# A change to a kernel

A Trainium2 kernel in raw Bass. Each change is traced through the code before it is run; then its result is given, and at the end why.

## The inputs

From the reference program:

~~~python
kernel_name = 'mk_conv_seq_d4_conv_nchw256_r2_39f99b'
~~~

The reference program's inputs, by name, type and shape:

~~~text
x: float32 [32, 128, 32, 32]
L0_conv_weight: float32 [4, 4, 32]
L0_conv_bias: float32 [4, 32]
L1_conv_ln_w: float32 [128]
L1_conv_ln_b: float32 [128]
L1_conv_W_in: float32 [512, 128]
L1_conv_conv_w: float32 [256, 4]
L1_conv_conv_b: float32 [256]
L1_conv_W_x: float32 [40, 256]
L1_conv_W_dt: float32 [256, 8]
L1_conv_b_dt: float32 [256]
L1_conv_A_log: float32 [256, 16]
L1_conv_Dp: float32 [256]
L1_conv_W_out: float32 [128, 256]
L2_conv_Wq: float32 [128, 128]
L2_conv_bq: float32 [128]
L2_conv_Wk: float32 [128, 128]
L2_conv_bk: float32 [128]
L2_conv_Wv: float32 [128, 128]
L2_conv_bv: float32 [128]
L2_conv_gamma: float32 [1]
L3_conv_theta_w: float32 [64, 128]
L3_conv_phi_w: float32 [64, 128]
L3_conv_conv_w: float32 [128, 128]
L3_conv_gamma: float32 [128]
L3_conv_beta: float32 [128]
~~~

## The kernel

This version passes the check below. Parts that the changes do not touch are left out, as marked.

~~~python
from contextlib import ExitStack
import concourse.bass as bass
from concourse import mybir
NB, C, HH, WW = 32, 128, 32, 32
L = HH * WW
F = C // 4
DI = 2 * C
NH = DI // C
NS = 16
KC = 4
DR = C // 16
CH = 512
NCH = L // CH
BCR = 2 * NS
NROW = 3 * BCR
TB = L // 128
HD = C // 2
STEPS = NCH * NS
TILES = TB
GT = 2
NG = 2 * TILES // GT
GL = GT * 128
EPS0, EPS_LN, EPS_BN = 1e-5, 1e-5, 1e-5
def build(nc, x, w0, b0, ln_w, ln_b, w_in, conv_w, conv_b, w_x, w_dt, b_dt, a_log, dp, w_out,
          w_q, b_q, w_k, b_k, w_v, b_v, gam, th_w, ph_w, cv_w, bn_g, bn_b, out):
    fp32, bf16 = mybir.dt.float32, mybir.dt.bfloat16
    ALU = mybir.AluOpType
    ACT = mybir.ActivationFunctionType
    AX = mybir.AxisListType.X
    ctx = ExitStack()
    with ctx:
        def sb(name, shape, dt=fp32):
            return ctx.enter_context(nc.sbuf_tensor(name, shape, dt))
        def pb(name, shape):
            return ctx.enter_context(nc.psum_tensor(name, shape, fp32))
        def sem(name):
            return ctx.enter_context(nc.semaphore(name))
        x2_dram = nc.dram_tensor("x2_scratch", [NB, C, L], fp32).ap()
        f_dram = nc.dram_tensor("f_scratch", [NB, C, L], fp32).ap()
        ident = sb("ident", [128, 128])
        mask32 = sb("mask32", [128, 32])
        sel = sb("sel", [128, BCR, 128], bf16)
        cent = sb("cent", [128, 128])
        avg = sb("avg", [128, 128])
        m0 = sb("m0", [128, 128])
# ... lines 46 to 88 left out
        bc = sb("bc", [128, L], bf16)
        mid = sb("mid", [128, CH], bf16)
        da = sb("da", [128, 2, NH, CH])
        dbu = sb("dbu", [128, 2, NH, CH])
        hs = sb("hs", [128, 2, NH, CH])
        hlast = sb("hlast", [128, NS, NH])
        cs = sb("cs", [128, 2, CH])
        pa = sb("pa", [128, 2, NH, CH])
        pc = sb("pc", [128, NH, CH])
        x1 = sb("x1", [128, L])
        x1g = sb("x1g", [128, L])
        qa = sb("qa", [128, L])
        ka = sb("ka", [128, L])
# ... lines 102 to 114 left out
        SLOTS = len(fbuf)
        ROUNDS = NB // (2 * SLOTS)
        psE = pb("psE", [128, 2, CH])
        psY = pb("psY", [128, NH, CH])
        psR = pb("psR", [128, CH])
        psT = pb("psT", [128, 2, CH])
        psA = pb("psA", [128, CH])
        def flat(t):
            return t[:, :, :].rearrange("p a n -> p (a n)")
        def split(t):
            return flat(t).rearrange("p (j n) -> p j n", j=TB)
        S = {}
        def s(name):
            if name not in S:
                S[name] = sem(name)
            return S[name]
        for name in ("weights_in", "consts_made", "setup_chain", "mean0", "stats_chain", "stats_act",
                     "st_centred", "st_turned", "st_copied", "st_gram",
                     "x_in", "xr_in0", "xr_in1", "x2_out", "f_out", "fin_chain", "fin_act", "pe_setup",
                     "fscaled", "fsum"):
            s(name)
        for k in range(4):
            s(f"xl{k}")
        for k in range(SLOTS):
            s(f"fl{k}")
            s(f"out{k}")
        PER = dict(
            cent_mm=NCH, xcen_ok=NCH, sq_ok=NCH, var_mm=NCH, lnv_ok=NCH, rs_ok=NCH, xn_ok=NCH,
            xi_mm=2 * NCH, xi_ok=2 * NCH, tap0=2 * NCH, conv=2 * (KC - 1) * NCH, z_mm=2 * NCH, z_ok=2 * NCH, xc_ok=2 * NCH,
            dbl_mm=NCH, dt_ok=NCH, hi_ok=NCH, r1_ok=NCH, midb_ok=NCH, mid_ok=NCH, r2_ok=NCH, low_ok=NCH,
            dpre_mm=2 * NCH, sp_abs=2 * NCH, sp_relu=2 * NCH, sp_exp=2 * NCH, sp_ln=2 * NCH,
            delta_ok=2 * NCH, du_ok=2 * NCH,
            b_mm=STEPS, c_mm=STEPS, dbu_ok=STEPS, c_ok=STEPS, da_ok=2 * STEPS, h_ok=2 * STEPS,
            hlast_ok=NS, prod=STEPS, pair=STEPS // 2, pair_mm=STEPS // 2, g_ok=NCH,
            x1_mm=NCH, x1_ok=NCH, x1g_ok=NCH,
            q_mm=1, k_mm=2, v_mm=2, q_ok=1, k_ok=2, v_ok=2,
            e_mm=16, nm_ok=16, p_ok=16, turn=32, pt_ok=32, rinv_ok=16, pn_ok=16, av_mm=NG,
            out_ok=NG, bn_ok=NG // 2,
        )
        for name in PER:
            s(name)
        def wait(eng, name, b, k):
            value = b * PER[name] + k
            if isinstance(value, int) and value <= 0:
                return
            eng.wait_ge(S[name], value)
        def at(eng, name, value):
            if isinstance(value, int) and value <= 0:
                return
            eng.wait_ge(S[name], value)
        PARAMS = [
# ... lines 166 to 176 left out
        TILE_AT = [6, 7, 11, 12, 13, 14, 15, 16]
        TILE_STEP = {16 * m + TILE_AT[t]: (m, t) for m in range(2) for t in range(TILES)}
        LATE = 4
        AT_C, AT_X, AT_Z, AT_P = 2, 5, 9, 11
        AT_R, AT_Q, AT_V = 3, 4, 6
        def cols(c):
            return slice(c * CH, (c + 1) * CH)
        mark = {}
        with nc.Block() as block:
            @block.gpsimd
            def _(pool):
                n = [0]
                def link(ins):
                    n[0] += 1
                    ins.then_inc(S["consts_made"], 1)
                    pool.wait_ge(S["consts_made"], n[0])
                link(pool.memset(ident[:, :], 0.0))
                link(pool.affine_select(out=ident[:, :], in_=ident[:, :], compare_op=ALU.not_equal, fill=1.0,
# ... lines 195 to 204 left out
                def front(fb, fc, r):
                    h = {AT_P + 3: 0, AT_P + 4: 1}.get(r)
                    if h is not None:
                        i = 2 * fc + h + 1
                        wait(pool, "sp_relu", fb, i)
                        wait(pool, "sp_ln", fb, i)
                        pool.tensor_tensor(delta[:, h, cols(fc)], delta[:, h, cols(fc)], sp_l[:, h, :], ALU.add
                                           ).then_inc(S["delta_ok"], 1)
                        wait(pool, "delta_ok", fb, i)
                        wait(pool, "xc_ok", fb, i)
                        wait(pool, "x1_mm", fb - 1, fc + 1)
                        pool.tensor_tensor(du[:, h, cols(fc)], delta[:, h, cols(fc)], xc[:, h, cols(fc)], ALU.mult
                                           ).then_inc(S["du_ok"], 1)
                def products(b, k):
                    pair, sl = k // 2, k % 2
                    wait(pool, "h_ok", b, 2 * k + 2)
                    wait(pool, "c_ok", b, k + 1)
                    c_all = cs[:, sl, :].unsqueeze(1).to_broadcast([128, NH, CH])
                    if k % 2 == 0:
                        wait(pool, "pair_mm", b, pair - 1)
                        pool.tensor_tensor(pa[:, pair % 2, :, :], hs[:, sl, :, :], c_all, ALU.mult
                                           ).then_inc(S["prod"], 1)
                    else:
                        wait(pool, "pair", b, pair)
                        pool.tensor_tensor(pc[:, :, :], hs[:, sl, :, :], c_all, ALU.mult
                                           ).then_inc(S["prod"], 1)
                    if k < NS:
                        pool.tensor_copy(hlast[:, k, :], hs[:, sl, :, CH - 1]).then_inc(S["hlast_ok"], 1)
                    if k % 2 == 1:
                        wait(pool, "prod", b, k + 1)
                        pool.tensor_tensor(pa[:, pair % 2, :, :], pa[:, pair % 2, :, :], pc[:, :, :], ALU.add
                                           ).then_inc(S["pair"], 1)
                def image(b, scan, more):
                    for c in range(NCH):
                        for r in range(NS):
                            if c == 0 and scan:
                                front(b, 1, r)
                            if c == 1 and more:
                                front(b + 1, 0, r)
                            if scan:
                                products(b, NS * c + r)
# ... lines 246 to 253 left out
            def _(dve):
# ... lines 255 to 259 left out
                def link(ins, name="stats_chain"):
                    n[0] += 1
                    ins.then_inc(S[name], 1)
                    dve.wait_ge(S[name], n[0])
# ... lines 264 to 272 left out
                def stat(m):
                    for q in range(2):
                        at(dve, "st_turned", 2 * m + q + 1)
                        at(dve, "st_gram", 2 * m + q - 1)
                        dve.tensor_copy(turned[q], psT[:, q, :]).then_inc(S["st_copied"], 1)
# ... lines 278 to 292 left out
                def cov(i, j):
                    return q0[:, 5 * i + j:5 * i + j + 1]
                def mean(i):
                    return q0[:, 5 * i + 4:5 * i + 5]
                def low(i, j):
                    return q0[:, 20 + 4 * i + j:21 + 4 * i + j]
                def inv(i, j):
                    return q0[:, 36 + 4 * i + j:37 + 4 * i + j]
                def mix(k, i):
                    return q0[:, 52 + 4 * k + i:53 + 4 * k + i]
# ... lines 303 to 350 left out
                def front(fb, fc, r):
# ... lines 352 to 358 left out
                    if r == AT_Z + 2:
                        wait(dve, "r1_ok", fb, fc + 1)
                        dve.tensor_copy(mid[2 * BCR:NROW, :], rem[2 * BCR:NROW, 0, :]).then_inc(S["mid_ok"], 1)
                    if r == AT_Z + 3:
                        wait(dve, "mid_ok", fb, fc + 1)
                        dve.tensor_tensor(rem[2 * BCR:NROW, 1, :], rem[2 * BCR:NROW, 0, :], mid[2 * BCR:NROW, :],
                                          ALU.subtract).then_inc(S["r2_ok"], 1)
                    if r == AT_Z + 4:
                        wait(dve, "r2_ok", fb, fc + 1)
                        dve.tensor_copy(bc[2 * BCR:NROW, cols(fc)], rem[2 * BCR:NROW, 1, :]).then_inc(S["low_ok"], 1)
                def normed(fb, fc):
                    wait(dve, "rs_ok", fb, fc + 1)
                    wait(dve, "xcen_ok", fb, fc + 1)
                    dve.tensor_tensor(xn[:, :], xcen[:, :], rstd[:, :], ALU.mult).then_inc(S["xn_ok"], 1)
                def rows(fb, fc):
                    wait(dve, "dbl_mm", fb, fc + 1)
                    dve.tensor_copy(dts[NROW:NROW + DR, :], psE[NROW:NROW + DR, 0, :]).then_inc(S["dt_ok"], 1)
                    wait(dve, "hi_ok", fb, fc + 1)
                    dve.tensor_tensor(rem[0:NROW, 0, :], psE[0:NROW, 0, :], bc[0:NROW, cols(fc)], ALU.subtract
                                      ).then_inc(S["r1_ok"], 1)
                def inputs(b, k):
                    ch, sl = k // NS, k % 2
                    wait(dve, "b_mm", b, k + 1)
                    if k % NS == 0:
                        wait(dve, "du_ok", b, NH * (ch + 1))
                    wait(dve, "h_ok", b, 2 * (k - 1))
                    dve.tensor_tensor(dbu[:, sl, :, :], psR[:, :].unsqueeze(1).to_broadcast([128, NH, CH]),
                                      du[:, :, cols(ch)], ALU.mult).then_inc(S["dbu_ok"], 1)
                def scans(b, k):
                    ch, n_ = divmod(k, NS)
                    sl = k % 2
                    wait(dve, "prod", b, k - 1)
                    wait(dve, "hlast_ok", b, min(k - 1, NS))
                    if ch:
                        wait(dve, "hlast_ok", b, n_ + 1)
                    wait(dve, "dbu_ok", b, k + 1)
                    for h in range(NH):
                        wait(dve, "da_ok", b, 2 * k + h + 1)
                        dve.tensor_tensor_scan(hs[:, sl, h, :], da[:, sl, h, :], dbu[:, sl, h, :],
                                               hlast[:, n_, h:h + 1] if ch else 0.0, ALU.mult, ALU.add
                                               ).then_inc(S["h_ok"], 1)
                def gate(b, ch):
                    wait(dve, "pair_mm", b, NS // 2 * (ch + 1))
                    dve.tensor_tensor(g[:, :, cols(ch)], psY[:, :, :], sz[:, :, cols(ch)], ALU.mult
                                      ).then_inc(S["g_ok"], 1)
                def normalise(a, o):
                    if o - 1 in TILE_STEP:
                        m, t = TILE_STEP[o - 1]
                        i = TILES * m + t
                        sl = i % 2
                        wait(dve, "p_ok", a, i + 1)
                        dve.reciprocal(rinv[:, sl:sl + 1], rsum[:, sl:sl + 1]).then_inc(S["rinv_ok"], 1)
                        wait(dve, "rinv_ok", a, i + 1)
                        dve.tensor_scalar(p[:, sl, :], p[:, sl, :], rinv[:, sl:sl + 1], None, ALU.mult
                                          ).then_inc(S["pn_ok"], 1)
                def query(a):
                    wait(dve, "q_mm", a, 1)
                    dve.tensor_scalar(qa[:, :], flat(psE), c_bq, None, ALU.add).then_inc(S["q_ok"], 1)
                def row_max(a, o):
                    if o in TILE_STEP:
                        m, t = TILE_STEP[o]
                        i = TILES * m + t
                        wait(dve, "e_mm", a, i + 1)
                        wait(dve, "p_ok", a, i - 1)
                        dve.tensor_reduce(nm[:, i % 2:i % 2 + 1], flat(psE), AX, ALU.max, negate=True
                                          ).then_inc(S["nm_ok"], 1)
# ... lines 425 to 444 left out
                def image(b, scan, more, att, late):
                    for c in range(NCH):
                        for r in range(NS):
                            k = NS * c + r
                            now = [(b - 1, k)] if att else []
                            if late and k < LATE:
                                now.append((b - 2, 2 * NS + k))
                            if scan:
                                inputs(b, k)
                            front_of = (b, 1) if c == 0 and scan else (b + 1, 0) if c == 1 and more else None
                            if front_of and r == AT_C + 3:
                                normed(*front_of)
                            if front_of and r == AT_Z + 2:
                                rows(*front_of)
                            for a, o in now:
                                normalise(a, o)
                            if att and k == 2:
                                gate(b - 1, 1)
                            if scan and k == NS + 2:
                                gate(b, 0)
                            if front_of and r == AT_Z:
                                front(*front_of, r)
                            if scan:
                                scans(b, k)
                            if att and k == AT_Q + 1:
                                query(b - 1)
                            if front_of and r != AT_Z:
                                front(*front_of, r)
                            for a, o in now:
                                row_max(a, o)
                                attended(a, o)
# ... lines 476 to 497 left out
                def fin(i):
                    for k in range(SLOTS):
                        at(dve, "fscaled", i * SLOTS + k + 1)
                        dve.tensor_tensor(fbuf[k], fbuf[k], xbuf[k], ALU.add).then_inc(S["fsum"], 1)
# ... lines 502 to 505 left out
            def _(act):
# ... lines 507 to 511 left out
                def centre(i, k):
                    n = i * 4 + k
                    at(act, f"xl{k}", (i + 1) * 16)
                    at(act, "st_turned", 2 * (n - 1))
                    act.activation(centred[k % 2][:, :], slots[k][:, :], ACT.Identity, bias=c_nshift,
                                   accum_out=sums[:, bass.ds(n, 1)]).then_inc(S["st_centred"], 1)
# ... lines 518 to 526 left out
                def front(fb, fc, r):
# ... lines 528 to 532 left out
                    if r == AT_C + 2:
                        wait(act, "var_mm", fb, fc + 1)
                        act.activation(lnv[:, :], psE[:, 0, :], ACT.Ln, bias=c_v).then_inc(S["lnv_ok"], 1)
                        wait(act, "lnv_ok", fb, fc + 1)
                        act.activation(rstd[:, :], lnv[:, :], ACT.Exp, scale=-0.5).then_inc(S["rs_ok"], 1)
# ... lines 538 to 549 left out
                    if r == AT_Z:
                        for h in range(NH):
                            wait(act, "conv", fb, (KC - 1) * (NH * fc + h + 1))
                            act.activation(xc[:, h, cols(fc)], xc[:, h, cols(fc)], ACT.Silu).then_inc(S["xc_ok"], 1)
                        for h in range(NH):
                            wait(act, "z_mm", fb, 2 * fc + h + 1)
                            act.activation(sz[:, h, cols(fc)], psT[:, h, :], ACT.Silu, bias=c_wb[:, NH + h:NH + h + 1]
                                           ).then_inc(S["z_ok"], 1)
                    if r == AT_Z + 1:
                        wait(act, "dbl_mm", fb, fc + 1)
                        act.activation(bc[0:NROW, cols(fc)], psE[0:NROW, 0, :], ACT.Copy).then_inc(S["hi_ok"], 1)
                        act.preload_act_table_set("natural_log_exp_and_others")
                    if r in (AT_P, AT_P + 1):
                        h = r - AT_P
                        wait(act, "dpre_mm", fb, 2 * fc + h + 1)
                        act.activation(sp_e[:, h, :], psT[:, h, :], ACT.Abs, bias=c_bdt[:, h:h + 1]
                                       ).then_inc(S["sp_abs"], 1)
                        act.activation(delta[:, h, cols(fc)], psT[:, h, :], ACT.Relu, bias=c_bdt[:, h:h + 1]
# ... lines 568 to 574 left out
                def middle(fb, fc):
                    wait(act, "r1_ok", fb, fc + 1)
                    act.activation(bc[BCR:2 * BCR, cols(fc)], rem[BCR:2 * BCR, 0, :], ACT.Copy).then_inc(S["midb_ok"], 1)
                def decay(b, k):
                    ch, n = divmod(k, NS)
                    for h in range(NH):
                        if n == 0:
                            wait(act, "delta_ok", b, NH * ch + h + 1)
                        wait(act, "h_ok", b, 2 * (k - 2) + h + 1)
                        act.activation(da[:, k % 2, h, :], delta[:, h, cols(ch)], ACT.Exp,
                                       scale=neg_a[:, h, n:n + 1]).then_inc(S["da_ok"], 1)
                def c_row(b, k):
                    wait(act, "c_mm", b, k + 1)
                    wait(act, "prod", b, k - 1)
                    act.activation(cs[:, k % 2, :], psR[:, :], ACT.Copy).then_inc(S["c_ok"], 1)
                def turned_out(a, o):
                    if o - 1 in TILE_STEP:
                        m, t = TILE_STEP[o - 1]
                        i = TILES * m + t
                        for q in range(2):
                            wait(act, "turn", a, 2 * i + q + 1)
                            if t % GT == 0:
                                wait(act, "av_mm", a, i // GT - 1)
                            act.activation(pt[:, i // GT % 2, 4 * q:4 * q + 4, 128 * (t % GT):128 * (t % GT) + 128],
                                           psT[:, q, :].rearrange("p (j i) -> p j i", j=4), ACT.Copy
                                           ).then_inc(S["pt_ok"], 1)
                def key(a, m):
                    wait(act, "k_mm", a, m + 1)
                    if m == 0:
                        act.activation(ka[:, :], flat(psT), ACT.Identity, bias=c_bk).then_inc(S["k_ok"], 1)
                    else:
                        act.activation(ka[:, :], flat(psT), ACT.Copy).then_inc(S["k_ok"], 1)
                def value(a, m):
                    wait(act, "v_mm", a, m + 1)
                    act.activation(va[:, :, :], split(psT), ACT.Copy).then_inc(S["v_ok"], 1)
                def residual(b, ch):
                    wait(act, "x1_mm", b, ch + 1)
                    act.activation(x1[:, cols(ch)], psE[:, 1, :], ACT.Identity, bias=c_c0).then_inc(S["x1_ok"], 1)
                    wait(act, "out_ok", b - 1, NG // 4 * (ch + 1))
                    act.activation(x1g[:, cols(ch)], psE[:, 1, :], ACT.Identity, bias=c_c0g).then_inc(S["x1g_ok"], 1)
                def numer(a, o):
                    if o in TILE_STEP:
                        m, t = TILE_STEP[o]
                        i = TILES * m + t
                        wait(act, "nm_ok", a, i + 1)
                        wait(act, "turn", a, 2 * (i - 1))
                        act.activation(p[:, i % 2, :], flat(psE), ACT.Exp, bias=nm[:, i % 2:i % 2 + 1],
                                       accum_out=rsum[:, i % 2:i % 2 + 1]).then_inc(S["p_ok"], 1)
                BEFORE_DECAY = (AT_C + 2, AT_Z + 1, AT_P + 1)
                def image(b, scan, more, att, late):
                    for c in range(NCH):
                        for r in range(NS):
                            k = NS * c + r
                            now = [(b - 1, k)] if att else []
                            if late and k < LATE:
                                now.append((b - 2, 2 * NS + k))
                            front_of = (b, 1) if c == 0 and scan else (b + 1, 0) if c == 1 and more else None
                            if att and r == AT_Q + 1:
                                key(b - 1, c)
                            if scan:
                                c_row(b, k)
                            if att and r == AT_V + 1:
                                value(b - 1, c)
                            for a, o in now:
                                if r == 1:
                                    turned_out(a, o)
                            if front_of and r in BEFORE_DECAY:
                                front(*front_of, r)
                            if scan and (k < STEPS - 1 or more):
                                decay(*((b, k + 1) if k < STEPS - 1 else (b + 1, 0)))
                            if att and k == AT_R:
                                residual(b - 1, 1)
                            if scan and k == NS + AT_R:
                                residual(b, 0)
                            if front_of and r not in BEFORE_DECAY and r != AT_P:
                                front(*front_of, r)
                            if front_of and r == AT_Z + 2:
                                middle(*front_of)
                            for a, o in now:
                                if r != 1:
                                    turned_out(a, o)
                            for a, o in now:
                                numer(a, o)
                            if front_of and r == AT_P:
                                front(*front_of, r)
# ... lines 660 to 674 left out
                def images(dram, i, k):
                    return dram[bass.ds(2 * (i * SLOTS + k), 2), :, :].rearrange("a c l -> c a l")
                def fin(i):
                    for k in range(SLOTS):
                        at(act, f"fl{k}", 32 * (i + 1))
                        act.activation(fbuf[k], fbuf[k], ACT.Identity, bias=c_t, scale=c_s).then_inc(S["fscaled"], 1)
                        if k:
                            store(i, k - 1)
                    store(i, SLOTS - 1)
                def store(i, k):
                    at(act, "fsum", i * SLOTS + k + 1)
                    act.dma_start(images(out, i, k), fbuf[k]).then_inc(S[f"out{k}"], 16)
# ... lines 687 to 690 left out
            def _(pe):
                def mm(dst, lhsT, rhs, start=True, stop=True):
                    return pe.matmul(dst, lhsT, rhs, start=start, stop=stop)
                def wide(dst, lhsT, rhs, rows=128):
                    for c in range(NCH):
                        last = mm(dst[0:rows, c, :], lhsT, rhs[:, c * CH:(c + 1) * CH])
                    return last
# ... lines 698 to 702 left out
                def st_turn(m, k, q):
                    at(pe, "st_centred", m + 1)
                    at(pe, "st_copied", 2 * (m - 1) + q + 1)
                    for j in range(4):
                        last = pe.transpose(psT[:, q, 128 * j:128 * j + 128],
                                            centred[k][:, (4 * q + j) * 128:(4 * q + j + 1) * 128], ident[:, :])
                    last.then_inc(S["st_turned"], 1)
                def st_gram(m, q, start=False, stop=False):
                    at(pe, "st_copied", 2 * m + q + 1)
                    for j in range(4):
                        blk = turned[q][:, 128 * j:128 * j + 128]
                        last = mm(psR[:, 0:128], blk, blk, start=start and j == 0, stop=stop and j == 3)
                    last.then_inc(S["st_gram"], 1)
                def stat(m, k, start=False):
                    for q in range(2):
                        st_turn(m + 1, 1 - k, q)
                        st_gram(m, q, start=start and q == 0)
# ... lines 720 to 736 left out
                pe.transpose(psY[:, 1, 0:128], m0[:, :], ident[:, :])
                mm(psY[:, 0, 0:1], m0[:, :], c_mean).then_inc(S["pe_setup"], 1)
                pe.wait_ge(S["stats_chain"], mark["m0_rows"])
                mm(psT[:, 0, 0:128], m0_rows[:, :], cent[:, :])
                mm(psT[:, 1, 0:1], cent[:, :], c_c0).then_inc(S["pe_setup"], 1)
                pe.wait_ge(S["stats_chain"], mark["m0_done"])
                def front(what, fb, fc, att):
                    if what == "centre":
                        at(pe, "x_in", 16 * (fb + 1))
                        wait(pe, "sp_relu", fb, 2 * fc)
                        if att:
                            wait(pe, "pt_ok", *att["turned7"])
                        mm(psT[:, 0, :], m0c[:, :], xin[:, cols(fc)]).then_inc(S["cent_mm"], 1)
                    if what == "gates":
                        if att:
# ... lines 752 to 754 left out
                        for h in range(NH):
                            mm(psT[:, h, :], w_in_t[:, DI + C * h:DI + C * h + C], xn[:, :]).then_inc(S["z_mm"], 1)
                    if what == "steps":
                        wait(pe, "dt_ok", fb, fc + 1)
                        wait(pe, "z_ok", fb, 2 * fc + 2)
                        for h in range(NH):
                            mm(psT[:, h, :], w_dt_t[NROW:NROW + DR, C * h:C * h + C], dts[NROW:NROW + DR, :]
                               ).then_inc(S["dpre_mm"], 1)
                    if what == "variance":
                        wait(pe, "sq_ok", fb, fc + 1)
                        if att:
                            wait(pe, "p_ok", *att["tile7"])
                        mm(psE[:, 0, :], avg[:, :], sq[:, :]).then_inc(S["var_mm"], 1)
                    if what == "inner":
                        wait(pe, "xn_ok", fb, fc + 1)
                        if att:
                            wait(pe, "k_ok", *att["k"])
                        for h in range(NH):
                            mm(psT[:, h, :], w_in_t[:, C * h:C * h + C], xn[:, :]).then_inc(S["xi_mm"], 1)
                    if what == "rows":
                        wait(pe, "xc_ok", fb, 2 * fc + 2)
                        if att:
                            wait(pe, "p_ok", *att["tile1"])
                        for h in range(NH):
                            last = mm(psE[0:NROW + DR, 0, :], w_x_t[:, h, :], xc[:, h, cols(fc)],
                                      start=(h == 0), stop=(h == NH - 1))
                        last.then_inc(S["dbl_mm"], 1)
                def b_row(b, k):
                    ch, n_ = divmod(k, NS)
                    if n_ == 0:
                        wait(pe, "low_ok", b, ch + 1)
                        wait(pe, "midb_ok", b, ch + 1)
                    wait(pe, "c_ok", b, k)
                    mm(psR[:, :], sel[0:NROW, n_, :], bc[0:NROW, cols(ch)]).then_inc(S["b_mm"], 1)
                def c_row(b, k):
                    ch, n_ = divmod(k, NS)
                    wait(pe, "dbu_ok", b, k + 1)
                    mm(psR[:, :], sel[0:NROW, NS + n_, :], bc[0:NROW, cols(ch)]).then_inc(S["c_mm"], 1)
                def sum_states(b, k):
                    pr, h = k // 2 - 1, k % 2
                    ch, q = divmod(pr, NS // 2)
                    if q == 0 and h == 0:
                        wait(pe, "g_ok", b, ch)
                    wait(pe, "pair", b, pr + 1)
                    last = mm(psY[:, h, :], ident[:, :], pa[:, pr % 2, h, :], start=(q == 0), stop=(q == NS // 2 - 1))
                    if h == 1:
                        last.then_inc(S["pair_mm"], 1)
                def skip_term(b, ch, h):
                    wait(pe, "xc_ok", b, NH * ch + h + 1)
                    mm(psY[:, h, :], dp_diag[:, h, :], xc[:, h, cols(ch)], start=False, stop=False)
                def residual(b, ch, front, late):
                    wait(pe, "g_ok", b, ch + 1)
                    at(pe, f"xr_in{ch}", 16 * (b + 1))
                    if late:
                        wait(pe, "p_ok", *late)
                    mm(psE[:, 1, :], m0[:, :], xres[:, cols(ch)], stop=False)
                    for h in range(NH):
                        last = mm(psE[:, 1, :], w_out_t[:, h, :], g[:, h, cols(ch)], start=False, stop=(h == NH - 1))
                    last.then_inc(S["x1_mm"], 1)
                def energy(a, m, t, front, scan):
# ... lines 815 to 818 left out
                        wait(pe, "k_ok", a, m + 1)
                        if m == 1 and front:
                            wait(pe, "lnv_ok", front[0], front[1] + 1)
                        if m == 1 and scan:
                            wait(pe, "x1g_ok", a + 1, 1)
                    if t == 2 and front:
                        for name in ("hi_ok", "dt_ok", "r1_ok"):
                            wait(pe, name, front[0], front[1] + 1)
                    wait(pe, "p_ok", a, i)
                    for c in range(NCH):
                        last = mm(psE[:, c, :], queries[:, 128 * t:128 * t + 128], ka[:, cols(c)])
                    last.then_inc(S["e_mm"], 1)
                def turn(a, m, t, front):
# ... lines 832 to 843 left out
                def values(a, m, t, half):
                    i = (TILES * m + t) // GT
                    if half == 0:
                        wait(pe, "out_ok", a, i)
                    wait(pe, "pt_ok", a, 2 * GT * (i + 1) - 1 + half)
                    for j in range(TB // 2 * half, TB // 2 * (half + 1)):
                        last = mm(psA[:, 0:GL], va[:, j, :], pt[:, i % 2, j, :], start=(j == 0), stop=(j == TB - 1))
                    if half:
                        last.then_inc(S["av_mm"], 1)
                def project(a, m, c, front, other):
# ... lines 854 to 864 left out
                    if m == 0:
                        if c == 0 and front:
                            wait(pe, "lnv_ok", front[0], front[1] + 1)
                        if c == 1:
                            wait(pe, "x1g_ok", a, NCH)
                        last = mm(psE[:, c, :], w_q_t[:, :], x1[:, cols(c)])
                        if c == NCH - 1:
                            last.then_inc(S["q_mm"], 1)
                def project_values(a, m, front):
                    if front:
                        wait(pe, "xi_ok", front[0], 2 * front[1] + 2)
                    wait(pe, "k_ok", a, m + 1)
                    src, w = ((x1, w_v_t), (x2, cv_t))[m]
                    for j in range(TB):
                        last = mm(split(psT)[:, j, :], src[:, 128 * j:128 * j + 128], w[:, :])
                    last.then_inc(S["v_mm"], 1)
                ORDER = [
# ... lines 882 to 898 left out
                FRONT = ("centre", "variance", "inner", "gates", "rows", "steps")
                def image(b, scan, more, att, late):
                    for c in range(NCH):
                        if c == 0:
                            front_of = (b, 1) if scan else None
                            old = (b - 2, 1) if late else None
                        else:
                            front_of = (b + 1, 0) if more else None
                            old = (b - 1, 0) if att else None
                        beside = {}
                        if old:
                            beside.update(turned7=(old[0], 16 * old[1] + 16), tile7=(old[0], 8 * old[1] + 8))
                        if att:
                            beside.update(k=(b - 1, c + 1), turned1=(b - 1, 16 * c + 4), tile1=(b - 1, 8 * c + 2))
                        for r in range(NS):
                            k = NS * c + r
                            now = [(b - 1, k)] if att else []
                            if late and k < LATE:
                                now.append((b - 2, 2 * NS + k))
                            need = beside if (old if r in (AT_C, AT_R) else att) else None
                            def work(names):
                                for what in names.split():
                                    if what in FRONT:
                                        if front_of:
                                            front(what, *front_of, need)
                                    elif what == "add":
                                        if scan and k >= 2:
                                            sum_states(b, k)
                                        elif att and k < 2:
                                            sum_states(b - 1, STEPS + k)
                                    elif what in ("skip0", "skip1"):
                                        if scan:
                                            skip_term(b, c, int(what == "skip1"))
                                    elif what == "residual":
                                        if att and c == 0:
                                            residual(b - 1, 1, front_of, (b - 2, 16) if late else None)
                                        if scan and c == 1:
                                            residual(b, 0, front_of, (b - 1, 8) if att else None)
                                    elif what in ("project0", "project1"):
                                        if att:
                                            project(b - 1, c, int(what == "project1"), front_of, late if c == 0 else scan)
                                    elif what == "project_values":
                                        if att:
                                            project_values(b - 1, c, front_of)
                                    for a, o in now:
                                        if what == "energy" and o in TILE_STEP:
                                            energy(a, *TILE_STEP[o], front_of, scan)
                                        if what == "turn" and o - 1 in TILE_STEP:
                                            turn(a, *TILE_STEP[o - 1], front_of)
                                        for half in range(2):
                                            last_tile = o - 2 - (half if what == "weigh" else 0)
                                            if (what == "weigh" or what == "weigh_rest" and half) and last_tile in TILE_STEP and TILE_STEP[last_tile][1] % GT == GT - 1:
                                                values(a, *TILE_STEP[last_tile], half)
                            before, between, after = ORDER[r]
                            work(before)
                            if scan:
                                c_row(b, k)
                            work(between)
                            if scan and (k < STEPS - 1 or more):
                                b_row(*((b, k + 1) if k < STEPS - 1 else (b + 1, 0)))
                            work(after)
                for what in FRONT:
                    front(what, 0, 0, None)
# ... lines 962 to 970 left out
            def _(sp):
                for dst, src in PARAMS:
                    sp.dma_start(dst, src).then_inc(S["weights_in"], 16)
                def load_stat(i, k):
                    at(sp, "st_centred", i * 4 + k - 3)
                    sp.dma_start(slots[k][:, :], x[bass.ds(i * 4 + k, 1), :, :].rearrange("a c l -> c (a l)")
                                 ).then_inc(S[f"xl{k}"], 16)
# ... lines 978 to 982 left out
                at(sp, "st_centred", NB)
                def load_x(b):
                    sp.dma_start(xin[:, :], x[bass.ds(b, 1), :, :].rearrange("a c l -> c (a l)")).then_inc(S["x_in"], 16)
                def load_residual(b, c):
                    sp.dma_start(xres[:, cols(c)], x[bass.ds(b, 1), :, cols(c)].rearrange("a c l -> c (a l)")
                                 ).then_inc(S[f"xr_in{c}"], 16)
                def image(b, scan, more, att, late):
                    if late:
                        wait(sp, "bn_ok", b - 2, NG // 2)
                        sp.dma_start(f_dram[bass.ds(b - 2, 1), :, :].rearrange("a c l -> c (a l)"), fa[:, :]
                                     ).then_inc(S["f_out"], 16)
                    if att and scan:
                        wait(sp, "x1_mm", b - 1, 2)
                        load_residual(b, 1)
                    if more:
                        wait(sp, "cent_mm", b, 2)
                        load_x(b + 1)
                    if scan:
                        wait(sp, "x1_mm", b, 1)
                        if more:
                            load_residual(b + 1, 0)
                    if att:
                        wait(sp, "out_ok", b - 1, NG // 2)
                        sp.dma_start(x2_dram[bass.ds(b - 1, 1), :, :].rearrange("a c l -> c (a l)"), x2[:, :]
                                     ).then_inc(S["x2_out"], 16)
                def images(dram, i, k):
                    return dram[bass.ds(2 * (i * SLOTS + k), 2), :, :].rearrange("a c l -> c a l")
                def load_fin(i):
                    for k in range(SLOTS):
                        at(sp, f"out{k}", 16 * i)
                        sp.dma_start(fbuf[k], images(f_dram, i, k)).then_inc(S[f"fl{k}"], 16)
                        sp.dma_start(xbuf[k], images(x2_dram, i, k)).then_inc(S[f"fl{k}"], 16)
                load_x(0)
                load_residual(0, 0)
                load_residual(0, 1)
                image(0, True, True, False, False)
                image(1, True, True, True, False)
                with sp.Fori(2, NB - 1) as b:
                    image(b, True, True, True, True)
                image(NB - 1, True, False, True, True)
                wait(sp, "x1_mm", NB, 0)
                at(sp, "f_out", 16 * 2 * SLOTS)
                at(sp, "x2_out", 16 * 2 * SLOTS)
# ... lines 1026 to 1034 left out
def kernel(x, L0_conv_weight, L0_conv_bias, L1_conv_ln_w, L1_conv_ln_b, L1_conv_W_in, L1_conv_conv_w, L1_conv_conv_b,
# ... lines 1036 to 1041 left out
    def col(v):
        return np.asarray(v).reshape(C, 1)
    def halves(v):
        v = np.asarray(v).reshape(NH, C, -1).transpose(1, 0, 2)
        return v
# ... lines 1047 to 1059 left out
    aps = {k: nc.dram_tensor(k, v.shape, mybir.dt.from_np(v.dtype), kind="ExternalInput").ap() for k, v in arrays.items()}
    out = nc.dram_tensor("out", (NB, C, L), mybir.dt.float32, kind="ExternalOutput").ap()
# ... lines 1062 to 1065 left out
~~~

## The check

Each version is built for the chip and then run in the instruction-level simulator with its race detector on. The run must end, and the outputs must be finite and agree with the reference within bounds. A version can fail by a data race, a semaphore race, a deadlock, NaN or inf, wrong values, a read of memory that it has not written, or a refusal by the build. The simulator fills memory that was never written with NaN and refuses most reads of bytes that still belong to an earlier tile.

## Change 1, to the kernel above

~~~diff
--- before.py
+++ after.py
@@ -20,6 +20,7 @@
 GT = 2
 NG = 2 * TILES // GT
 GL = GT * 128
+RING = 4
 EPS0, EPS_LN, EPS_BN = 1e-5, 1e-5, 1e-5
 def build(nc, x, w0, b0, ln_w, ln_b, w_in, conv_w, conv_b, w_x, w_dt, b_dt, a_log, dp, w_out,
           w_q, b_q, w_k, b_k, w_v, b_v, gam, th_w, ph_w, cv_w, bn_g, bn_b, out):
@@ -36,6 +37,7 @@
         def sem(name):
             return ctx.enter_context(nc.semaphore(name))
         x2_dram = nc.dram_tensor("x2_scratch", [NB, C, L], fp32).ap()
+        c_dram = nc.dram_tensor("c_scratch", [NCH, NS, CH], fp32).ap()
         f_dram = nc.dram_tensor("f_scratch", [NB, C, L], fp32).ap()
         ident = sb("ident", [128, 128])
         mask32 = sb("mask32", [128, 32])
@@ -92,7 +94,8 @@
         dbu = sb("dbu", [128, 2, NH, CH])
         hs = sb("hs", [128, 2, NH, CH])
         hlast = sb("hlast", [128, NS, NH])
-        cs = sb("cs", [128, 2, CH])
+        cs = sb("cs", [128, RING, 2, CH])
+        crow = sb("crow", [BCR, CH])
         pa = sb("pa", [128, 2, NH, CH])
         pc = sb("pc", [128, NH, CH])
         x1 = sb("x1", [128, L])
@@ -131,8 +134,10 @@
         for name in ("weights_in", "consts_made", "setup_chain", "mean0", "stats_chain", "stats_act",
                      "st_centred", "st_turned", "st_copied", "st_gram",
                      "x_in", "xr_in0", "xr_in1", "x2_out", "f_out", "fin_chain", "fin_act", "pe_setup",
-                     "fscaled", "fsum"):
+                     "fscaled", "fsum", "c_stored"):
             s(name)
+        for k in range(RING):
+            s(f"cl{k}")
         for k in range(4):
             s(f"xl{k}")
         for k in range(SLOTS):
@@ -141,10 +146,10 @@
         PER = dict(
             cent_mm=NCH, xcen_ok=NCH, sq_ok=NCH, var_mm=NCH, lnv_ok=NCH, rs_ok=NCH, xn_ok=NCH,
             xi_mm=2 * NCH, xi_ok=2 * NCH, tap0=2 * NCH, conv=2 * (KC - 1) * NCH, z_mm=2 * NCH, z_ok=2 * NCH, xc_ok=2 * NCH,
-            dbl_mm=NCH, dt_ok=NCH, hi_ok=NCH, r1_ok=NCH, midb_ok=NCH, mid_ok=NCH, r2_ok=NCH, low_ok=NCH,
+            dbl_mm=NCH, dt_ok=NCH, hi_ok=NCH, crow_ok=NCH, r1_ok=NCH, midb_ok=NCH, mid_ok=NCH, r2_ok=NCH, low_ok=NCH,
             dpre_mm=2 * NCH, sp_abs=2 * NCH, sp_relu=2 * NCH, sp_exp=2 * NCH, sp_ln=2 * NCH,
             delta_ok=2 * NCH, du_ok=2 * NCH,
-            b_mm=STEPS, c_mm=STEPS, dbu_ok=STEPS, c_ok=STEPS, da_ok=2 * STEPS, h_ok=2 * STEPS,
+            b_mm=STEPS, dbu_ok=STEPS, da_ok=2 * STEPS, h_ok=2 * STEPS,
             hlast_ok=NS, prod=STEPS, pair=STEPS // 2, pair_mm=STEPS // 2, g_ok=NCH,
             x1_mm=NCH, x1_ok=NCH, x1g_ok=NCH,
             q_mm=1, k_mm=2, v_mm=2, q_ok=1, k_ok=2, v_ok=2,
@@ -218,8 +223,8 @@
                 def products(b, k):
                     pair, sl = k // 2, k % 2
                     wait(pool, "h_ok", b, 2 * k + 2)
-                    wait(pool, "c_ok", b, k + 1)
-                    c_all = cs[:, sl, :].unsqueeze(1).to_broadcast([128, NH, CH])
+                    at(pool, f"cl{pair % RING}", (b * (STEPS // 2 // RING) + pair // RING + 1) * 16)
+                    c_all = cs[:, pair % RING, sl, :].unsqueeze(1).to_broadcast([128, NH, CH])
                     if k % 2 == 0:
                         wait(pool, "pair_mm", b, pair - 1)
                         pool.tensor_tensor(pa[:, pair % 2, :, :], hs[:, sl, :, :], c_all, ALU.mult
@@ -558,6 +563,8 @@
                     if r == AT_Z + 1:
                         wait(act, "dbl_mm", fb, fc + 1)
                         act.activation(bc[0:NROW, cols(fc)], psE[0:NROW, 0, :], ACT.Copy).then_inc(S["hi_ok"], 1)
+                        at(act, "c_stored", (fb * NCH + fc) * 16)
+                        act.activation(crow[:, :], psE[0:BCR, 0, :], ACT.Copy).then_inc(S["crow_ok"], 1)
                         act.preload_act_table_set("natural_log_exp_and_others")
                     if r in (AT_P, AT_P + 1):
                         h = r - AT_P
@@ -583,10 +590,6 @@
                         wait(act, "h_ok", b, 2 * (k - 2) + h + 1)
                         act.activation(da[:, k % 2, h, :], delta[:, h, cols(ch)], ACT.Exp,
                                        scale=neg_a[:, h, n:n + 1]).then_inc(S["da_ok"], 1)
-                def c_row(b, k):
-                    wait(act, "c_mm", b, k + 1)
-                    wait(act, "prod", b, k - 1)
-                    act.activation(cs[:, k % 2, :], psR[:, :], ACT.Copy).then_inc(S["c_ok"], 1)
                 def turned_out(a, o):
                     if o - 1 in TILE_STEP:
                         m, t = TILE_STEP[o - 1]
@@ -631,8 +634,6 @@
                             front_of = (b, 1) if c == 0 and scan else (b + 1, 0) if c == 1 and more else None
                             if att and r == AT_Q + 1:
                                 key(b - 1, c)
-                            if scan:
-                                c_row(b, k)
                             if att and r == AT_V + 1:
                                 value(b - 1, c)
                             for a, o in now:
@@ -784,12 +785,8 @@
                     if n_ == 0:
                         wait(pe, "low_ok", b, ch + 1)
                         wait(pe, "midb_ok", b, ch + 1)
-                    wait(pe, "c_ok", b, k)
+                    wait(pe, "dbu_ok", b, k)
                     mm(psR[:, :], sel[0:NROW, n_, :], bc[0:NROW, cols(ch)]).then_inc(S["b_mm"], 1)
-                def c_row(b, k):
-                    ch, n_ = divmod(k, NS)
-                    wait(pe, "dbu_ok", b, k + 1)
-                    mm(psR[:, :], sel[0:NROW, NS + n_, :], bc[0:NROW, cols(ch)]).then_inc(S["c_mm"], 1)
                 def sum_states(b, k):
                     pr, h = k // 2 - 1, k % 2
                     ch, q = divmod(pr, NS // 2)
@@ -822,7 +819,7 @@
                         if m == 1 and scan:
                             wait(pe, "x1g_ok", a + 1, 1)
                     if t == 2 and front:
-                        for name in ("hi_ok", "dt_ok", "r1_ok"):
+                        for name in ("hi_ok", "crow_ok", "dt_ok", "r1_ok"):
                             wait(pe, name, front[0], front[1] + 1)
                     wait(pe, "p_ok", a, i)
                     for c in range(NCH):
@@ -951,8 +948,6 @@
                                                 values(a, *TILE_STEP[last_tile], half)
                             before, between, after = ORDER[r]
                             work(before)
-                            if scan:
-                                c_row(b, k)
                             work(between)
                             if scan and (k < STEPS - 1 or more):
                                 b_row(*((b, k + 1) if k < STEPS - 1 else (b + 1, 0)))
@@ -986,7 +981,27 @@
                 def load_residual(b, c):
                     sp.dma_start(xres[:, cols(c)], x[bass.ds(b, 1), :, cols(c)].rearrange("a c l -> c (a l)")
                                  ).then_inc(S[f"xr_in{c}"], 16)
+                def store_c(b, ch):
+                    wait(sp, "crow_ok", b, ch + 1)
+                    sp.dma_start(c_dram[ch, :, :], crow[NS:BCR, :]).then_inc(S["c_stored"], 16)
+                def load_c(b, pair):
+                    ch, q = divmod(pair, NS // 2)
+                    free = b * STEPS + 2 * (pair - RING) + 2
+                    if q == 0:
+                        at(sp, "c_stored", (b * NCH + ch + 1) * 16)
+                        free = (b * RING + 1) * (STEPS // RING) + 2 * (pair - RING) + 2 - STEPS // RING
+                    at(sp, "prod", free)
+                    sp.dma_start(cs[:, pair % RING, :, :].rearrange("p a n -> p (a n)"),
+                                 c_dram[ch:ch + 1, 2 * q:2 * q + 2, :].rearrange("c a n -> c (a n)").to_broadcast([128, 2 * CH])
+                                 ).then_inc(S[f"cl{pair % RING}"], 16)
                 def image(b, scan, more, att, late):
+                    def ahead(*pairs):
+                        for pair in pairs:
+                            if scan and pair < STEPS // 2:
+                                load_c(b, pair)
+                            elif scan and more:
+                                load_c(b + 1, pair - STEPS // 2)
+                    ahead(2, 3, 4)
                     if late:
                         wait(sp, "bn_ok", b - 2, NG // 2)
                         sp.dma_start(f_dram[bass.ds(b - 2, 1), :, :].rearrange("a c l -> c (a l)"), fa[:, :]
@@ -997,6 +1012,10 @@
                     if more:
                         wait(sp, "cent_mm", b, 2)
                         load_x(b + 1)
+                    ahead(5, 6)
+                    if scan:
+                        store_c(b, 1)
+                    ahead(7, 8, 9, 10, 11, 12)
                     if scan:
                         wait(sp, "x1_mm", b, 1)
                         if more:
@@ -1005,6 +1024,10 @@
                         wait(sp, "out_ok", b - 1, NG // 2)
                         sp.dma_start(x2_dram[bass.ds(b - 1, 1), :, :].rearrange("a c l -> c (a l)"), x2[:, :]
                                      ).then_inc(S["x2_out"], 16)
+                    ahead(13, 14)
+                    if more:
+                        store_c(b + 1, 0)
+                    ahead(15, 16, 17)
                 def images(dram, i, k):
                     return dram[bass.ds(2 * (i * SLOTS + k), 2), :, :].rearrange("a c l -> c a l")
                 def load_fin(i):
@@ -1015,6 +1038,9 @@
                 load_x(0)
                 load_residual(0, 0)
                 load_residual(0, 1)
+                store_c(0, 0)
+                load_c(0, 0)
+                load_c(0, 1)
                 image(0, True, True, False, False)
                 image(1, True, True, True, False)
                 with sp.Fori(2, NB - 1) as b:
~~~

### Trace

1. The diff, in order.
   - `RING = 4`.
   - `c_dram` [2, 16, 512] fp32.
   - `cs` grows to [128, 4, 2, 512]; new `crow` [32, 512].
   - Semaphores `c_stored` and `cl0`..`cl3`; PER gains `crow_ok` and loses `c_mm`, `c_ok`.
   - `products` waits on `cl` and reads `cs[:, pair % RING, sl, :]`.
   - ACT `front` at r = 10 copies `psE[0:BCR, 0, :]` to `crow`.
   - ACT and PE `c_row` are removed; `b_row` waits `dbu_ok` instead of `c_ok`.
   - `energy` adds `crow_ok`.
   - SP gains `store_c`, `load_c`, `ahead`.

2. Space and names. `cs` goes from 4096 to 16384 bytes per partition, and `crow` adds 2048, so growth is 14336 bytes. Allocations are left out, so no total can be formed. The printed uses of `c_ok` and `c_mm` all disappear. Parts of `attended`, `energy`, `front`, `project` and `turn` are left out and are not guessed at.

3. Values. `b_row` picks rows `n_` and the old `c_row` picked `NS + n_`, so C is rows 16..31 of each 32-row copy. `crow[NS:BCR, :]` is those 16 rows in fp32. Pair p has ch = p // 8 and q = p % 8, and its load takes rows 2q and 2q+1, the C rows for steps n = 2q and 2q+1. `products` reads `sl = k % 2`. The source is [1, 1024] broadcast to 128 partitions and the destination is [128, 1024]. Shapes agree, and a DMA source may repeat.

4. Ring reuse: can a load overwrite a live slot? After pair p, `prod` is 32b + 2p + 2. For q ≠ 0, `free` = 32b + 2(p-4) + 2, the exact count after pair p-4. For q = 0, (4b+1)·8 - 8 = 32b, giving the same value. At b = 0, pair 0 gives -6, so there is no wait; pair 4 waits 2; pair 8 waits 10; pair 15 waits 24. Both products of the older pair have finished by then.

5. `cl` counts: each slot takes 4 loads per image. Pair 0 of image 0 waits 16, pair 4 waits 32, pair 15 on `cl3` waits 64, and pair 0 of image 1 on `cl0` waits 80. The next load on a slot follows `prod` for the old pair, which itself followed the `cl` wait. One DMA per `cl` is in flight at a time, so increments cannot mix.

6. DRAM and `crow`. Before `load_c` for q = 0, `c_stored` must reach 16(2b + ch + 1). `store_c(b + 1, 0)` follows load 14, which waits for pair 10's products, so pairs 0..7 have landed. `store_c(b, 1)` follows load 6, which waits 32b + 6, so the previous image's pairs 8..15 are done. ACT rewrites `crow` only at `c_stored` ≥ 16(2fb + fc), after the earlier stores. Two stores never share `c_stored` in flight, because pairs 16 and 8 wait for the preceding store. These accesses close.

7. Does the new SP order deadlock? In image b, pairs 2..4 need products up to k = 1, and pairs 0 and 1 came earlier. While SP waits for `bn_ok`, `x1_mm` and `cent_mm`, Pool has data through k = 9. Pairs 5 and 6 extend that to k = 13, and `crow` of (b, 1) is produced by ACT at step 10. Pairs 7..12 reach k = 25; `x1_mm(b, 1)` belongs near k = 19, and tile 7 of the first map near k = 18 for `out_ok`. Pairs 13 and 14 reach k = 29; `crow` of (b+1, 0) appears at k = 26. Pairs 15..17 follow. The last image has `more` false, so it skips 16 and 17; the drain image issues no `load_c` and no `store_c`. The printed waits form no cycle.

8. Removed waits. `b_row(b, k)` needs the previous `dbu` to have read `psR`; `dbu_ok` ≥ 32b + k says so. ACT overwrites `bc` for the next front after `dbl_mm`, from a matmul behind the old `b_row` reads of that half. The Trainium skill's TensorE page states that matmuls start and complete in program order. This closes.

9. New `psE` read against PE writers. `energy` at t == 2 waits `crow_ok`. For the next `variance`, PE has already passed `b_row`'s `midb_ok`; `middle` is behind `crow` on strict-FIFO ACT. The writer side closes.

10. New `psE` read against the DVE reader of the same bank. ACT now issues the `hi_ok` copy of `psE[0:NROW, 0, :]`, then the copy `psE[0:BCR, 0, :]` into `crow`. DVE `rows` does `wait(dve, "hi_ok", fb, fc + 1)`, then reads `psE[0:NROW, 0, :]` for `r1_ok`. The bank is 512 fp32 = 2 KiB, and both touch partitions 0..31: bank 0 of `psE`, quadrant 0. Is there an order between them?

11. `hi_ok` is incremented before `crow` starts, so it says nothing about `crow`'s end. The only printed waits on `crow_ok` are in PE `energy` and SP `store_c`; none is on DVE before `r1_ok`. ACT does not wait for `r1_ok` before `crow`; `middle` waits for it later. At r = 11 DVE `inputs` waits on `b_mm`, `dbu` and `h_ok` state, and the preceding scan used decays issued before `crow`. So the two reads are unordered. For (0, 0), `at(act, "c_stored", 0)` is no wait, so `crow` can follow `hi_ok` at once, exactly when DVE is released.

12. Are two reads harmless? The Trainium skill's page "PSUM — Partial Sum Buffer" says that two engines on one bank × quadrant at once collide, with ScalarE-read against VectorE-read included. The older pair, `hi` on rows 0..95 and `dt` on rows 96..103, used different quadrants and is no counterexample. No bytes are changed by either, so a detector looking only for writes would let it through; whether the simulator flags read against read is the main uncertainty.

13. Weighing. Ring, counts, DRAM reuse, deadlock and replaced waits close in the printed lines. Space cannot be totalled. The remaining fault is the ACT `crow` copy beside the DVE `r1_ok` subtract, open first at the (0, 0) front and repeated for every later front. The forecast is a reported PSUM bank conflict, with a pass as the close alternative if reads alone are not checked.

Verdict before the run: it fails with a data race (chance of passing: 45 in 100).

### Result

The version failed with a data race.

~~~text
PsumBankConflict: PSUM bank conflict (core 0): DVE READ(psE) and the earlier Activation READ(psE) both use PSUM bank 0, partitions 0-31, and nothing orders them: the earlier instruction is Activation instruction #52 and engine DVE is only synchronized with Activation instructions through #51.
Prior Instruction I-4189 : ACT Activation out=[dt.float32@crow_set:[[512, 32], [1, 512]]] in=[dt.float32@psE_set:[[1024, 32], [1, 512]], 0, 1, 0] func=ActivationFunctionType.Copy  update:S[crow_ok]++1
Current Instruction I-1485 : DVE TensorTensor wait:S[hi_ok]>=1 out=[dt.float32@rem_set:[[1024, 96], [1, 512]]] in=[dt.float32@psE_set:[[1024, 96], [1, 512]], dt.bfloat16@bc_set:[[1024, 96], [1, 512]]] op=AluOpType.subtract  update:S[r1_ok]++1
~~~

## Trying a fix

Steps 10 to 12 found this: Activation #52 is the `crow` copy, #51 the `hi_ok` copy, and I-1485 the `r1_ok` subtract in `rows`, on `psE` bank 0, partitions 0-31. DVE must also wait for `crow_ok`; this one reader needs it.

~~~diff
--- before.py
+++ after.py
@@ -380,4 +380,5 @@
                     dve.tensor_copy(dts[NROW:NROW + DR, :], psE[NROW:NROW + DR, 0, :]).then_inc(S["dt_ok"], 1)
                     wait(dve, "hi_ok", fb, fc + 1)
+                    wait(dve, "crow_ok", fb, fc + 1)
                     dve.tensor_tensor(rem[0:NROW, 0, :], psE[0:NROW, 0, :], bc[0:NROW, cols(fc)], ALU.subtract
                                       ).then_inc(S["r1_ok"], 1)
~~~

The subtract now starts after both ACT reads of quadrant 0; the `dts` copy reads only quadrant 3. `crow` needs just the preceding store, whose SP waits are for earlier products, so the added wait closes no cycle in the printed lines. It takes no space, and its count is one per front, as for `hi_ok`. The risk left is a second fault hidden behind the first, in the DMA ring, its counts or the removed waits; the trace found these sound. Chance of passing: 81 in 100.

The patched version passed the check.

The run confirms the added `crow_ok` wait in the simulator; the version was not run on a chip. It cures the fault, giving up the overlap of the two reads. The forecast's "whose SP waits are for earlier products" is too narrow: `store_c(b, 1)` also stands behind `bn_ok`, `x1_mm` and `cent_mm` waits. Issuing the `crow` copy before the `bc` copy would let `hi_ok` cover both, which is not tried here.

## Why change 1 failed

The rule comes from the PSUM page of the Trainium skill: two engines must not touch one bank × quadrant together, reads against reads included. That page measured a ScalarE read against a VectorE read raising `PSUM_COLLISION`. Before the change the `bc` copy was the last ACT read of that bank × quadrant ahead of the subtract, so `hi_ok` covered it. A chip's result would be at risk whenever the reads overlap.

The trace in hindsight. Steps 10 and 11 decided it, and both hold but for one detail of step 11: at r = 11 the printed `inputs` waits on `b_mm` and `h_ok`, and it raises `dbu_ok` rather than waiting on it.

The result settles the doubt in step 12: the checker does flag a read against a read. The space total that step 2 could not form is settled by the build having reached simulation, and the pass of the patched version bears out steps 4 to 9 for that check. Step 7's placing of `x1_mm` near k = 19 and tile 7 near k = 18 likely leaned in part on the omitted `ORDER` and `attended`.

To carry over. When a second PSUM read is added behind one whose semaphore releases another engine onto the same bank and quadrant, check that the two engines' accesses are ordered, even if both only read: the other engine waits for the last read, or the added read waits for the other engine's access.
